# A chunked GRU over a sequence, with a residual add

A Trainium2 kernel in raw Bass, and a series of changes to it. Each change is traced through the code, then its result is given.

Time is cut into 32 blocks of four steps; a hardware loop on each compute engine runs ten rounds over three ring slots and two blocks are peeled. TensorE accumulates each gate's recurrent product in the PSUM tensors `acc` from scaled fp16 high and low halves of weights and state, and fills its idle gaps with the next block's input products in `x_acc`. ScalarE evacuates those products with their bias and applies the sigmoids and tanhs, VectorE sums the gates and forms the new state, GpSimd unscales the state and adds `x`, and SyncE moves blocks between HBM and SBUF. The weights pass through three staging buffers, two of which are views of `x_part`. Cross-engine order, and most same-engine order where data passes between instructions, comes from explicit semaphores with running counts.

## The reference

~~~python
import numpy as np
import jax
import jax.numpy as jnp
def _softmax(x, axis=-1):
    return jax.nn.softmax(x, axis=axis)
def _gelu(x):
    return jax.nn.gelu(x, approximate=True)
def _silu(x):
    return jax.nn.silu(x)
def _sigmoid(x):
    return jax.nn.sigmoid(x)
def _layernorm(x, axis=-1, eps=1e-05):
    m = jnp.mean(x, axis=axis, keepdims=True)
    v = jnp.var(x, axis=axis, keepdims=True)
    return (x - m) / jnp.sqrt(v + eps)
def _scatter_add(tgt, idx, src, axis=0):
    return tgt.at[idx].add(src)
def _segment_sum(src, seg, n):
    return jax.ops.segment_sum(src, seg, n)
kernel_name = 'mk_cond_resid_d1_seqx_r2_fb1bed'
def setup_inputs(seed: int=0):
    np.random.seed(seed)
    _w = jnp.asarray
    def _rec_inputs():
        import jax
        import jax.numpy as jnp
        _rk = jax.random.key(seed)
        x = -0.000125 + 0.9999 * jax.random.normal(jax.random.fold_in(_rk, 1), (64, 128, 512), jnp.float32)
        _lenS = 128 - jax.random.randint(jax.random.fold_in(_rk, 7), (64,), 0, max(1, 128 // 4) + 1, jnp.int32)
        _lenS2 = 128 - jax.random.randint(jax.random.fold_in(_rk, 8), (64,), 0, max(1, 128 // 4) + 1, jnp.int32)
        cond_1024 = -0.00493535 + 1.00056 * jax.random.normal(jax.random.fold_in(_rk, 11), (64, 512), jnp.float32)
        return (x, cond_1024)
    x, cond_1024 = _rec_inputs()
    def _L0_cond_setup():
        import jax, jax.numpy as jnp
        import numpy as np
        INPUT_DIM = 512
        HIDDEN_DIM = 512
        CHUNK_SIZE = 4
        def _linear_params(key, fan_in, fan_out):
            kw, kb = jax.random.split(key)
            bound = 1.0 / np.sqrt(fan_in)
            W = jax.random.uniform(kw, (fan_in, fan_out), jnp.float32, -bound, bound)
            b = jax.random.uniform(kb, (fan_out,), jnp.float32, -bound, bound)
            return (W, b)
        def _gru_forward(x, h0, Wz, bz, Wr, br, Wh, bh, Wp, bp):
            B, T, D = x.shape
            t = jnp.arange(T)
            do_prop = ((t + 1) % CHUNK_SIZE == 0) & (t < T - 1)
            xs = jnp.transpose(x, (1, 0, 2))
            def step(h, inp):
                x_t, prop = inp
                comb = jnp.concatenate([x_t, h], axis=-1)
                z = jax.nn.sigmoid(comb @ Wz + bz)
                r = jax.nn.sigmoid(comb @ Wr + br)
                comb2 = jnp.concatenate([x_t, r * h], axis=-1)
                h_cand = jnp.tanh(comb2 @ Wh + bh)
                h_new = (1.0 - z) * h + z * h_cand
                h_next = jnp.where(prop, jnp.tanh(h_new @ Wp + bp), h_new)
                return (h_next, h_new)
            _, ys = jax.lax.scan(step, h0, (xs, do_prop))
            return jnp.transpose(ys, (1, 0, 2))
        key = jax.random.key(seed)
        ks = jax.random.split(key, 6)
        x = jax.random.normal(ks[0], (64, 256, INPUT_DIM), jnp.float32)
        h0 = jax.random.normal(ks[1], (64, HIDDEN_DIM), jnp.float32)
        Wz, bz = _linear_params(ks[2], INPUT_DIM + HIDDEN_DIM, HIDDEN_DIM)
        Wr, br = _linear_params(ks[3], INPUT_DIM + HIDDEN_DIM, HIDDEN_DIM)
        Wh, bh = _linear_params(ks[4], INPUT_DIM + HIDDEN_DIM, HIDDEN_DIM)
        Wp, bp = _linear_params(ks[5], HIDDEN_DIM, HIDDEN_DIM)
        return {'x': x, 'h0': h0, 'Wz': Wz, 'bz': bz, 'Wr': Wr, 'br': br, 'Wh': Wh, 'bh': bh, 'Wp': Wp, 'bp': bp}
    _L0_cond_all = _L0_cond_setup()
    _L0_cond_in = {k: v for k, v in _L0_cond_all.items() if k in ('Wz', 'bz', 'Wr', 'br', 'Wh', 'bh', 'Wp', 'bp')}
    del _L0_cond_all
    return {'x': x, 'cond_1024': cond_1024, 'L0_cond_Wz': _L0_cond_in['Wz'], 'L0_cond_bz': _L0_cond_in['bz'], 'L0_cond_Wr': _L0_cond_in['Wr'], 'L0_cond_br': _L0_cond_in['br'], 'L0_cond_Wh': _L0_cond_in['Wh'], 'L0_cond_bh': _L0_cond_in['bh'], 'L0_cond_Wp': _L0_cond_in['Wp'], 'L0_cond_bp': _L0_cond_in['bp']}
def reference(x, cond_1024, L0_cond_Wz, L0_cond_bz, L0_cond_Wr, L0_cond_br, L0_cond_Wh, L0_cond_bh, L0_cond_Wp, L0_cond_bp):
    import jax
    import jax.numpy as jnp
    def _L0_cond_ref(x, h0, Wz, bz, Wr, br, Wh, bh, Wp, bp):
        import jax, jax.numpy as jnp
        import numpy as np
        INPUT_DIM = 512
        HIDDEN_DIM = 512
        CHUNK_SIZE = 4
        def _linear_params(key, fan_in, fan_out):
            kw, kb = jax.random.split(key)
            bound = 1.0 / np.sqrt(fan_in)
            W = jax.random.uniform(kw, (fan_in, fan_out), jnp.float32, -bound, bound)
            b = jax.random.uniform(kb, (fan_out,), jnp.float32, -bound, bound)
            return (W, b)
        def _gru_forward(x, h0, Wz, bz, Wr, br, Wh, bh, Wp, bp):
            B, T, D = x.shape
            t = jnp.arange(T)
            do_prop = ((t + 1) % CHUNK_SIZE == 0) & (t < T - 1)
            xs = jnp.transpose(x, (1, 0, 2))
            def step(h, inp):
                x_t, prop = inp
                comb = jnp.concatenate([x_t, h], axis=-1)
                z = jax.nn.sigmoid(comb @ Wz + bz)
                r = jax.nn.sigmoid(comb @ Wr + br)
                comb2 = jnp.concatenate([x_t, r * h], axis=-1)
                h_cand = jnp.tanh(comb2 @ Wh + bh)
                h_new = (1.0 - z) * h + z * h_cand
                h_next = jnp.where(prop, jnp.tanh(h_new @ Wp + bp), h_new)
                return (h_next, h_new)
            _, ys = jax.lax.scan(step, h0, (xs, do_prop))
            return jnp.transpose(ys, (1, 0, 2))
        return _gru_forward(x, h0, Wz, bz, Wr, br, Wh, bh, Wp, bp)
    x = x + _L0_cond_ref(x, cond_1024, L0_cond_Wz, L0_cond_bz, L0_cond_Wr, L0_cond_br, L0_cond_Wh, L0_cond_bh, L0_cond_Wp, L0_cond_bp)
    return x
_drawn_inputs = setup_inputs
def setup_inputs(seed=0):
    import zlib
    import numpy as np
    out = dict(_drawn_inputs(seed))
    spreads = {}
    factors = {'L0_cond_bz': 28.431,
     'L0_cond_Wr': 23.515,
     'L0_cond_br': 64.0,
     'L0_cond_bh': 4.394,
     'L0_cond_bp': 7.723}
    for name, (base, spread) in spreads.items():
        noise = np.random.default_rng([zlib.crc32(name.encode()), seed]).standard_normal(out[name].shape)
        drawn = base * np.exp(spread * noise) if base else spread * noise
        out[name] = jnp.asarray(drawn.astype(out[name].dtype))
    for name, factor in factors.items():
        out[name] = (out[name] * factor).astype(out[name].dtype)
    return out
~~~

## The kernel

This version passes the check below.

~~~python
from contextlib import ExitStack
import concourse.bass as bass
from concourse import mybir
ALU = mybir.AluOpType
ACT = mybir.ActivationFunctionType
F32 = mybir.dt.float32
F32R = mybir.dt.float32r
F16 = mybir.dt.float16
U32 = mybir.dt.uint32
AX_X = mybir.AxisListType.X
ABS_MAX = bass.bass_isa.ReduceOp.absmax
P = 128
CHUNK = 4
RING = 3
X_BANKS = 4
R, Z, C, PROP = range(4)
GATES = 3
EXP_MASK = 0x7F800000
TOP = 14
TINY = 2.0**-80
FILL = [(8, 22, 0), (8, 22, 0), (8, 22, 0), (6, 24, 24)]
def gru_kernel(nc, x, h0, wz, wr, wh, wp, biases, out):
    BLOCKS, _, KC, _, B = x.shape
    H = wp.shape[0]
    D = wr.shape[0] - H
    assert D == H == KC * P
    N = CHUNK * B
    GROUPS = GATES * KC
    PER_GROUP = 3 * KC
    assert sum(map(sum, FILL)) == GROUPS * PER_GROUP
    LOOPS = (BLOCKS - 2) // RING
    PEELED = BLOCKS - LOOPS * RING
    assert PEELED == 2
    rows = "(k p) n -> p k n"
    w_in = {R: wr[0:D, :].rearrange(rows, p=P), Z: wz[0:D, :].rearrange(rows, p=P), C: wh[0:D, :].rearrange(rows, p=P)}
    w_rec = {R: wr[D:, :].rearrange(rows, p=P), Z: wz[D:, :].rearrange(rows, p=P),
             C: wh[D:, :].rearrange(rows, p=P), PROP: wp.rearrange(rows, p=P)}
    with ExitStack() as ctx:
        def sb(name, shape, dt=F32):
            return ctx.enter_context(nc.sbuf_tensor(name, shape, dt))
        def sem(name):
            return ctx.enter_context(nc.semaphore(name))
        win_hi = [sb(f"win_hi{g}", [P, KC, H], F32R) for g in range(GATES)]
        win_lo = [sb(f"win_lo{g}", [P, KC, H], F32R) for g in range(GATES)]
        wrec_hi = [sb(f"wrec_hi{g}", [P, KC, H], F16) for g in range(4)]
        wrec_lo = [sb(f"wrec_lo{g}", [P, KC, H], F16) for g in range(4)]
        bias = sb("bias", [P, 4, KC])
        prop_bias = sb("prop_bias", [P, KC, B])
        x_blk = [sb(f"x_blk{n}", [P, KC, CHUNK, B]) for n in range(RING)]
        x_hi = [sb(f"x_hi{n}", [P, KC, N], F32R) for n in range(RING)]
        x_lo = [sb(f"x_lo{n}", [P, KC, N], F32R) for n in range(RING)]
        x_part = [sb(f"x_part{n}", [P, GATES, KC, CHUNK, B]) for n in range(RING)]
        stage = [sb("stage0", [P, KC, H])[:]] + [
            x_part[n][:, 0:2].rearrange("p g j s b -> p (g j s b)").rearrange("p (k n) -> p k n", k=KC) for n in (1, 2)]
        out_blk = [sb(f"out_blk{n}", [P, KC, CHUNK, B]) for n in range(RING)]
        h_even_odd = [sb("h_even", [P, KC, B]), sb("h_odd", [P, KC, B])]
        h_prop = sb("h_prop", [P, KC, B])
        h_split = sb("h_split", [P, KC, 2, B], F16)
        q_split = sb("q_split", [P, KC, 2, B], F16)
        p_split = sb("p_split", [P, KC, 2, B], F16)
        part = [sb(f"part{g}", [P, KC, B]) for g in range(4)]
        gate = [sb(f"gate{g}", [P, KC, B]) for g in range(4)]
        q_full = sb("q_full", [P, KC, B])
        keep = sb("keep", [P, KC, B])
        new = sb("new", [P, KC, B])
        unscaled = sb("unscaled", [P, KC, B])
        ones = new
        h_unscale_row = sb("h_unscale_row", [P, KC, B])
        HS = 4
        mag = sb("mag", [P, 5])
        mag_all = sb("mag_all", [P, 5])
        pow2 = sb("pow2", [P, 5])
        inv_pow2 = sb("inv_pow2", [P, 5])
        scale = sb("scale", [P, 5])
        unscale = sb("unscale", [P, 5])
        h_scale, h_unscale = scale[:, HS:HS + 1], unscale[:, HS:HS + 1]
        acc = [ctx.enter_context(nc.psum_tensor(f"acc{g}", [P, KC, 2, B], F32)) for g in range(4)]
        x_acc = [ctx.enter_context(nc.psum_tensor(f"x_acc{n}", [P, 2, N], F32)) for n in range(X_BANKS)]
        h0_loaded, bias_loaded = sem("h0_loaded"), sem("bias_loaded")
        w_loaded = [sem(f"w_loaded{n}") for n in range(3)]
        x_loaded = [sem(f"x_loaded{n}") for n in range(RING)]
        out_stored = [sem(f"out_stored{n}") for n in range(RING)]
        mag_ready, mag_reduced = sem("mag_ready"), sem("mag_reduced")
        scale_step, scale_ready, unscale_ready = sem("scale_step"), sem("scale_ready"), sem("unscale_ready")
        win_hi_ready, win_lo_ready = sem("win_hi_ready"), sem("win_lo_ready")
        wrec_hi_ready, wrec_lo_ready = sem("wrec_hi_ready"), sem("wrec_lo_ready")
        ones_ready, rows_ready = sem("ones_ready"), sem("rows_ready")
        x_hi_ready, x_lo_ready = sem("x_hi_ready"), sem("x_lo_ready")
        x_group_summed, x_group_out = sem("x_group_summed"), sem("x_group_out")
        product_done = [sem(f"product_done{g}") for g in range(4)]
        part_ready = [sem(f"part_ready{g}") for g in range(4)]
        gate_summed = [sem(f"gate_summed{g}") for g in range(4)]
        gate_ready = [sem(f"gate_ready{g}") for g in range(4)]
        q_hi_ready, q_full_ready, q_lo_ready = sem("q_hi_ready"), sem("q_full_ready"), sem("q_lo_ready")
        keep_ready, new_ready = sem("keep_ready"), sem("new_ready")
        h_new_ready, h_prop_ready = sem("h_new_ready"), sem("h_prop_ready")
        h_hi_ready, h_lo_ready = sem("h_hi_ready"), sem("h_lo_ready")
        p_hi_ready, p_lo_ready = sem("p_hi_ready"), sem("p_lo_ready")
        out_unscaled, out_ready = sem("out_unscaled"), sem("out_ready")
        WEIGHTS = [(0, R), (0, Z), (0, C), (1, R), (1, Z), (1, C), (1, PROP)]
        def slot(off):
            return off % RING
        def turn(i, off):
            return i + off // RING + 1
        block = ctx.enter_context(nc.Block())
        @block.sync
        def _(sp):
            def load_weight(n):
                rec, g = WEIGHTS[n]
                if n >= 3:
                    was = n - 3
                    if WEIGHTS[was][0]:
                        sp.wait_ge(wrec_hi_ready, was - 2)
                        sp.wait_ge(wrec_lo_ready, was - 2)
                    else:
                        sp.wait_ge(win_hi_ready, was + 1)
                        sp.wait_ge(win_lo_ready, was + 1)
                sp.dma_start(stage[n % 3], (w_rec if rec else w_in)[g]).then_inc(w_loaded[n % 3], 16)
            def load_x(m, n):
                sp.dma_start(x_blk[n][:], x[bass.ds(m, 1)].rearrange("m p k s b -> (m p) k s b")).then_inc(x_loaded[n], 16)
            load_x(0, 0)
            load_weight(0)
            load_weight(1)
            sp.dma_start(h_prop[:], h0).then_inc(h0_loaded, 16)
            sp.dma_start(bias[:], biases).then_inc(bias_loaded, 16)
            load_weight(2)
            load_x(1, 1)
            for n in range(3, 6):
                load_weight(n)
            load_x(2, 2)
            load_weight(6)
            def store_out(m, i, u):
                sp.wait_ge(out_ready, CHUNK * m + CHUNK)
                sp.dma_start(out[bass.ds(m, 1)].rearrange("m p k s b -> (m p) k s b"), out_blk[u][:]).then_inc(out_stored[u], 16)
            with sp.Fori(0, (BLOCKS - RING) // RING) as i:
                for u in range(RING):
                    store_out(RING * i + u, i, u)
                    load_x(RING * i + u + RING, u)
            for m in range((BLOCKS - RING) // RING * RING, BLOCKS):
                store_out(m, m // RING, m % RING)
                if m + RING < BLOCKS:
                    load_x(m + RING, m % RING)
            for n in range(RING):
                sp.wait_ge(out_stored[n], 16 * len(range(n, BLOCKS, RING)))
        @block.gpsimd
        def _(pool):
            for n, col in enumerate([HS, R, Z, C, PROP]):
                pool.wait_ge(mag_ready, n + 1)
                nc.gpsimd.partition_all_reduce(mag_all[:, col:col + 1], mag[:, col:col + 1], P, ABS_MAX).then_inc(mag_reduced, 1)
            def add_x(i, off):
                u, m = slot(off), RING * i + off
                for s in range(CHUNK):
                    t = CHUNK * m + s
                    pool.wait_ge(h_new_ready, t + 1)
                    nc.gpsimd.tensor_tensor(unscaled[:], h_even_odd[s % 2][:], h_unscale_row[:], ALU.mult).then_inc(out_unscaled, 1)
                    if s == 0:
                        pool.wait_ge(out_stored[u], 16 * (turn(i, off) - 1))
                    pool.wait_ge(out_unscaled, t + 1)
                    nc.gpsimd.tensor_tensor(out_blk[u][:, :, s, :], unscaled[:], x_blk[u][:, :, s, :], ALU.add).then_inc(out_ready, 1)
            pool.wait_ge(rows_ready, KC + 1)
            with pool.Fori(0, LOOPS) as i:
                for u in range(RING):
                    add_x(i, u)
            for u in range(PEELED):
                add_x(LOOPS, u)
        @block.scalar
        def _(act):
            def split_x(i, off, q):
                u = slot(off)
                if q == 0:
                    act.wait_ge(x_loaded[u], 16 * turn(i, off))
                nc.scalar.copy(x_hi[u][:, q, :], x_blk[u][:, q, :, :].rearrange("p s b -> p (s b)")).then_inc(x_hi_ready, 1)
            def copy_group(i, off, n):
                m, u = RING * i + off, slot(off)
                act.wait_ge(x_group_summed, GROUPS * m + n + 1)
                g, j = divmod(n, KC)
                nc.scalar.activation(x_part[u][:, g, j, :, :].rearrange("p s b -> p (s b)"), x_acc[n % X_BANKS][:, 0, :],
                                     ACT.Identity, bias=bias[:, g, j:j + 1]).then_inc(x_group_out, 1)
            for q in range(KC):
                split_x(0, 0, q)
            for n, (rec, g) in enumerate(WEIGHTS[:GATES]):
                act.wait_ge(w_loaded[n % 3], 16)
                nc.scalar.copy(win_hi[g][:], stage[n % 3]).then_inc(win_hi_ready, 1)
            act.wait_ge(bias_loaded, 16)
            def split_rec(n):
                g = WEIGHTS[n][1]
                act.wait_ge(w_loaded[n % 3], 16 * (n // 3 + 1))
                act.wait_ge(scale_ready, n - GATES + 2)
                nc.scalar.activation(wrec_hi[g][:], stage[n % 3], ACT.Copy, scale=scale[:, g:g + 1]).then_inc(wrec_hi_ready, 1)
            for n in range(4):
                copy_group(0, 0, n)
            for q in range(KC):
                split_x(0, 1, q)
            split_rec(3)
            for n in range(4, 8):
                copy_group(0, 0, n)
            split_rec(4)
            for n in range(8, 12):
                copy_group(0, 0, n)
            split_rec(5)
            split_rec(6)
            def squash(g, func, count):
                act.wait_ge(gate_summed[g], count)
                nc.scalar.activation(gate[g][:], gate[g][:], func).then_inc(gate_ready[g], 1)
            def steps(i, off, x_next=True, x_split=True):
                m = RING * i + off
                done = issued = 0
                for s in range(CHUNK):
                    t = CHUNK * m + s
                    gaps = FILL[s]
                    def copy_finished(gap):
                        nonlocal done, issued
                        issued += gaps[gap]
                        while x_next and done < issued // PER_GROUP:
                            copy_group(i, off + 1, done)
                            done += 1
                    squash(R, ACT.Sigmoid, t + 1)
                    copy_finished(0)
                    squash(Z, ACT.Sigmoid, t + 1)
                    squash(C, ACT.Tanh, t + 1)
                    if x_split:
                        split_x(i, off + 2, s)
                    copy_finished(1)
                    if s == CHUNK - 1 and x_next:
                        squash(PROP, ACT.Tanh, m + 1)
                        copy_finished(2)
            with act.Fori(0, LOOPS) as i:
                for u in range(RING):
                    steps(i, u)
            steps(LOOPS, 0, x_split=False)
            steps(LOOPS, 1, x_next=False, x_split=False)
        @block.vector
        def _(dve):
            def flat(ap):
                return ap.rearrange("p k b -> p (k b)")
            def split_x(off, n, q):
                u = slot(off)
                dve.wait_ge(x_hi_ready, n + 1)
                nc.vector.tensor_tensor(x_lo[u][:, q, :], x_blk[u][:, q, :, :].rearrange("p s b -> p (s b)"),
                                        x_hi[u][:, q, :].bitcast(F32), ALU.subtract).then_inc(x_lo_ready, 1)
            steps_done = [0]
            def small(ins):
                steps_done[0] += 1
                ins.then_inc(scale_step, 1)
                dve.wait_ge(scale_step, steps_done[0])
            def magnitude(col, src, least):
                small(nc.vector.tensor_reduce(mag[:, col:col + 1], src, AX_X, ALU.max, apply_absolute_value=True))
                nc.vector.tensor_scalar(mag[:, col:col + 1], mag[:, col:col + 1], least, None, ALU.max).then_inc(mag_ready, 1)
            def make_scale(col, n):
                one = slice(col, col + 1)
                dve.wait_ge(mag_reduced, n)
                small(nc.vector.tensor_scalar(pow2[:, one].bitcast(U32), mag_all[:, one].bitcast(U32), EXP_MASK, None,
                                              ALU.bitwise_and))
                small(nc.vector.tensor_scalar(inv_pow2[:, one].bitcast(U32), pow2[:, one].bitcast(U32), EXP_MASK, None,
                                              ALU.bitwise_xor))
                nc.vector.tensor_scalar(scale[:, one], inv_pow2[:, one], 2.0 ** (TOP - 1), None, ALU.mult).then_inc(scale_ready, 1)
                if col == HS:
                    nc.vector.tensor_scalar(unscale[:, one], pow2[:, one], 2.0**-TOP, None, ALU.mult).then_inc(unscale_ready, 1)
                    dve.wait_ge(unscale_ready, 1)
                else:
                    nc.vector.tensor_scalar(unscale[:, one], pow2[:, one], h_unscale, 2.0**-TOP, ALU.mult,
                                            ALU.mult).then_inc(unscale_ready, 1)
            for q in range(KC):
                split_x(0, q, q)
            for n in range(GATES):
                g = WEIGHTS[n][1]
                dve.wait_ge(win_hi_ready, n + 1)
                nc.vector.tensor_tensor(win_lo[g][:], stage[n % 3], win_hi[g][:].bitcast(F32), ALU.subtract).then_inc(win_lo_ready, 1)
                if n == 1:
                    dve.wait_ge(h0_loaded, 16)
                    magnitude(HS, flat(h_prop[:]), 1.0)
            make_scale(HS, 1)
            dve.wait_ge(scale_ready, 1)
            nc.vector.tensor_scalar(h_prop[:], h_prop[:], h_scale, None, ALU.mult).then_inc(h_prop_ready, 1)
            dve.wait_ge(h_prop_ready, 1)
            nc.vector.tensor_copy(h_split[:, :, 0, :], h_prop[:]).then_inc(h_hi_ready, 1)
            dve.wait_ge(h_hi_ready, 1)
            nc.vector.tensor_tensor(h_split[:, :, 1, :], h_prop[:], h_split[:, :, 0, :], ALU.subtract).then_inc(h_lo_ready, 1)
            def split_rec(n):
                g = WEIGHTS[n][1]
                dve.wait_ge(wrec_hi_ready, n - GATES + 1)
                nc.vector.scalar_tensor_tensor(out=wrec_lo[g][:].rearrange("p k n -> p (k n)"),
                                               in0=stage[n % 3].rearrange("p k n -> p (k n)"), scalar=scale[:, g:g + 1],
                                               in1=wrec_hi[g][:].rearrange("p k n -> p (k n)"), op0=ALU.mult,
                                               op1=ALU.subtract).then_inc(wrec_lo_ready, 1)
            def rec_scale(n):
                g = WEIGHTS[n][1]
                dve.wait_ge(w_loaded[n % 3], 16 * (n // 3 + 1))
                magnitude(g, stage[n % 3].rearrange("p k n -> p (k n)"), TINY)
                make_scale(g, n - GATES + 2)
            rec_scale(3)
            split_rec(3)
            for q in range(KC):
                split_x(1, KC + q, q)
            for n in range(4, 7):
                rec_scale(n)
                split_rec(n)
            dve.wait_ge(bias_loaded, 16)
            nc.vector.memset(ones[:], 1.0).then_inc(ones_ready, 1)
            dve.wait_ge(ones_ready, 1)
            for j in range(KC):
                nc.vector.tensor_scalar(prop_bias[:, j, :], ones[:, j, :], bias[:, PROP, j:j + 1], None, ALU.mult).then_inc(rows_ready, 1)
            nc.vector.tensor_scalar(h_unscale_row[:], ones[:], h_unscale, None, ALU.mult).then_inc(rows_ready, 1)
            dve.wait_ge(rows_ready, KC + 1)
            def sum_gate(g, count, added):
                dve.wait_ge(product_done[g], count)
                nc.vector.scalar_tensor_tensor(out=part[g][:], in0=acc[g][:, :, 0, :], scalar=unscale[:, g:g + 1], in1=added,
                                               op0=ALU.mult, op1=ALU.add).then_inc(part_ready[g], 1)
                dve.wait_ge(part_ready[g], count)
                nc.vector.scalar_tensor_tensor(out=gate[g][:], in0=acc[g][:, :, 1, :], scalar=unscale[:, g:g + 1], in1=part[g][:],
                                               op0=ALU.mult, op1=ALU.add).then_inc(gate_summed[g], 1)
            def steps(i, off, last=False, x_split=True):
                m, u = RING * i + off, slot(off)
                for s in range(CHUNK):
                    t = CHUNK * m + s
                    prop = s == CHUNK - 1 and not last
                    h_in = h_prop if s == 0 else h_even_odd[(s - 1) % 2]
                    h_out = h_even_odd[s % 2]
                    if s == 0:
                        dve.wait_ge(x_group_out, GROUPS * (m + 1))
                    sum_gate(R, t + 1, x_part[u][:, R, :, s, :])
                    dve.wait_ge(gate_ready[R], t + 1)
                    nc.vector.tensor_tensor(q_split[:, :, 0, :], gate[R][:], h_in[:], ALU.mult).then_inc(q_hi_ready, 1)
                    nc.vector.tensor_tensor(q_full[:], gate[R][:], h_in[:], ALU.mult).then_inc(q_full_ready, 1)
                    dve.wait_ge(q_hi_ready, t + 1)
                    dve.wait_ge(q_full_ready, t + 1)
                    nc.vector.tensor_tensor(q_split[:, :, 1, :], q_full[:], q_split[:, :, 0, :], ALU.subtract).then_inc(q_lo_ready, 1)
                    sum_gate(Z, t + 1, x_part[u][:, Z, :, s, :])
                    sum_gate(C, t + 1, x_part[u][:, C, :, s, :])
                    dve.wait_ge(gate_ready[Z], t + 1)
                    nc.vector.scalar_tensor_tensor(out=keep[:], in0=gate[Z][:], scalar=-1.0, in1=h_in[:], op0=ALU.add,
                                                   op1=ALU.mult).then_inc(keep_ready, 1)
                    dve.wait_ge(gate_ready[C], t + 1)
                    nc.vector.scalar_tensor_tensor(out=new[:], in0=gate[C][:], scalar=h_scale, in1=gate[Z][:], op0=ALU.mult,
                                                   op1=ALU.mult).then_inc(new_ready, 1)
                    dve.wait_ge(keep_ready, t + 1)
                    dve.wait_ge(new_ready, t + 1)
                    split = p_split if prop else h_split
                    hi_ready, n_hi = (p_hi_ready, m + 1) if prop else (h_hi_ready, t + 2)
                    lo_ready = p_lo_ready if prop else h_lo_ready
                    nc.vector.tensor_tensor(split[:, :, 0, :], new[:], keep[:], ALU.subtract).then_inc(hi_ready, 1)
                    dve.wait_ge(out_ready, t)
                    nc.vector.tensor_tensor(h_out[:], new[:], keep[:], ALU.subtract).then_inc(h_new_ready, 1)
                    dve.wait_ge(hi_ready, n_hi)
                    dve.wait_ge(h_new_ready, t + 1)
                    nc.vector.tensor_tensor(split[:, :, 1, :], h_out[:], split[:, :, 0, :], ALU.subtract).then_inc(lo_ready, 1)
                    if x_split:
                        split_x(off + 2, KC * (m + 2) + s, s)
                    if prop:
                        sum_gate(PROP, m + 1, prop_bias[:])
                        dve.wait_ge(gate_ready[PROP], m + 1)
                        nc.vector.tensor_scalar(h_split[:, :, 0, :], gate[PROP][:], h_scale, None, ALU.mult).then_inc(h_hi_ready, 1)
                        nc.vector.tensor_scalar(h_prop[:], gate[PROP][:], h_scale, None, ALU.mult).then_inc(h_prop_ready, 1)
                        dve.wait_ge(h_hi_ready, t + 2)
                        dve.wait_ge(h_prop_ready, m + 2)
                        nc.vector.tensor_tensor(h_split[:, :, 1, :], h_prop[:], h_split[:, :, 0, :], ALU.subtract).then_inc(h_lo_ready, 1)
            with dve.Fori(0, LOOPS) as i:
                for u in range(RING):
                    steps(i, u)
            steps(LOOPS, 0, x_split=False)
            steps(LOOPS, 1, last=True, x_split=False)
        @block.tensor
        def _(pe):
            def x_products(i, off):
                m, u = RING * i + off, slot(off)
                pe.wait_ge(x_hi_ready, KC * (m + 1))
                pe.wait_ge(x_lo_ready, KC * (m + 1))
                for n in range(GROUPS):
                    g, j = divmod(n, KC)
                    cols = slice(j * P, (j + 1) * P)
                    if not isinstance(m, int) or m * GROUPS + n >= X_BANKS:
                        pe.wait_ge(x_group_out, GROUPS * m + n + 1 - X_BANKS)
                    pairs = [(w, v, k) for k in range(KC)
                             for w, v in ((win_hi, x_hi), (win_hi, x_lo), (win_lo, x_hi))]
                    for c, (w, v, k) in enumerate(pairs):
                        mm = nc.tensor.matmul(x_acc[n % X_BANKS][:, 0, :], w[g][:, k, cols], v[u][:, k, :],
                                              start=c == 0, stop=c == PER_GROUP - 1)
                        if c == PER_GROUP - 1:
                            mm.then_inc(x_group_summed, 1)
                        yield
            def issue(products, count):
                for _ in range(count):
                    next(products)
            def recurrent(g, split, hi_ready, lo_ready, count):
                if hi_ready:
                    pe.wait_ge(hi_ready, count)
                for k in range(KC):
                    for j in range(KC):
                        nc.tensor.matmul(acc[g][:, j, 0, :], wrec_lo[g][:, k, j * P:(j + 1) * P], split[:, k, 0, :],
                                         start=k == 0 and j == 0, stop=False, skip_group_check=True)
                if lo_ready:
                    pe.wait_ge(lo_ready, count)
                for k in range(KC):
                    for j in range(KC):
                        mm = nc.tensor.matmul(acc[g][:, j, :, :].rearrange("p a b -> p (a b)"), wrec_hi[g][:, k, j * P:(j + 1) * P],
                                              split[:, k, :, :].rearrange("p a b -> p (a b)"),
                                              start=False, stop=k == KC - 1, skip_group_check=True)
                mm.then_inc(product_done[g], 1)
            first = x_products(0, 0)
            for g in range(GATES):
                pe.wait_ge(win_hi_ready, g + 1)
                pe.wait_ge(win_lo_ready, g + 1)
                issue(first, KC * PER_GROUP)
            pe.wait_ge(wrec_hi_ready, 4)
            pe.wait_ge(wrec_lo_ready, 4)
            def steps(i, off, last=False):
                m = RING * i + off
                x_next = None if last else x_products(i, off + 1)
                for s in range(CHUNK):
                    t = CHUNK * m + s
                    gaps = (0, 0, 0) if last else FILL[s]
                    recurrent(R, h_split, h_hi_ready, h_lo_ready, t + 1)
                    recurrent(Z, h_split, None, None, None)
                    issue(x_next, gaps[0])
                    recurrent(C, q_split, q_hi_ready, q_lo_ready, t + 1)
                    issue(x_next, gaps[1])
                    if s == CHUNK - 1 and not last:
                        recurrent(PROP, p_split, p_hi_ready, p_lo_ready, m + 1)
                        issue(x_next, gaps[2])
            with pe.Fori(0, LOOPS) as i:
                for u in range(RING):
                    steps(i, u)
            steps(LOOPS, 0)
            steps(LOOPS, 1, last=True)
def kernel(x, cond_1024, L0_cond_Wz, L0_cond_bz, L0_cond_Wr, L0_cond_br, L0_cond_Wh, L0_cond_bh, L0_cond_Wp, L0_cond_bp):
    import numpy as np
    import concourse.bacc as bacc
    from concourse.bass_utils import run_bass_kernel_spmd
    B, T, D = x.shape
    kc, blocks = D // P, T // CHUNK
    x = np.asarray(x)
    x_laid = x.reshape(B, blocks, CHUNK, kc, P).transpose(1, 4, 3, 2, 0)
    h0_laid = np.asarray(cond_1024).reshape(B, kc, P).transpose(2, 1, 0)
    biases = np.stack([np.asarray(b).reshape(kc, P).T for b in (L0_cond_br, L0_cond_bz, L0_cond_bh, L0_cond_bp)], axis=1)
    given = {"x": x_laid, "h0": h0_laid, "wz": L0_cond_Wz, "wr": L0_cond_Wr, "wh": L0_cond_Wh, "wp": L0_cond_Wp, "biases": biases}
    arrays = {f"{n}_dram": np.ascontiguousarray(np.asarray(a)) for n, a in given.items()}
    nc = bacc.Bacc("TRN2", target_bir_lowering=False, num_devices=1)
    args = [nc.dram_tensor(n, a.shape, mybir.dt.from_np(a.dtype), kind="ExternalInput").ap() for n, a in arrays.items()]
    out = nc.dram_tensor("out_dram", x_laid.shape, F32, kind="ExternalOutput").ap()
    gru_kernel(nc, *args, out)
    result = run_bass_kernel_spmd(nc, [arrays], core_ids=[0])
    got = result.results[0]["out_dram"]
    return np.ascontiguousarray(got.transpose(4, 0, 3, 2, 1)).reshape(B, T, D)
~~~

## The check

Each version is built for the chip and then run in the instruction-level simulator with its race detector on. The run must end, and the outputs must be finite and agree with the reference within bounds. A version can fail by a data race (a PSUM bank conflict among them), a semaphore race, a deadlock, NaN or inf, wrong values, a read of memory that it has not written, or a refusal by the build. The simulator fills memory that was never written with NaN and refuses most reads of bytes that still belong to an earlier tile.

## Change 1, to the kernel above

~~~diff
--- before.py
+++ after.py
@@ -78,8 +78,7 @@
         x_acc = [ctx.enter_context(nc.psum_tensor(f"x_acc{n}", [P, 2, N], F32)) for n in range(X_BANKS)]
         h0_loaded, bias_loaded = sem("h0_loaded"), sem("bias_loaded")
         w_loaded = [sem(f"w_loaded{n}") for n in range(3)]
-        x_loaded = [sem(f"x_loaded{n}") for n in range(RING)]
-        out_stored = [sem(f"out_stored{n}") for n in range(RING)]
+        slot_moved = [sem(f"slot_moved{n}") for n in range(RING)]
         mag_ready, mag_reduced = sem("mag_ready"), sem("mag_reduced")
         scale_step, scale_ready, unscale_ready = sem("scale_step"), sem("scale_ready"), sem("unscale_ready")
         win_hi_ready, win_lo_ready = sem("win_hi_ready"), sem("win_lo_ready")
@@ -100,8 +99,8 @@
         WEIGHTS = [(0, R), (0, Z), (0, C), (1, R), (1, Z), (1, C), (1, PROP)]
         def slot(off):
             return off % RING
-        def turn(i, off):
-            return i + off // RING + 1
+        def moved(i, off):
+            return 32 * (i + off // RING) + 16
         block = ctx.enter_context(nc.Block())
         @block.sync
         def _(sp):
@@ -117,7 +116,7 @@
                         sp.wait_ge(win_lo_ready, was + 1)
                 sp.dma_start(stage[n % 3], (w_rec if rec else w_in)[g]).then_inc(w_loaded[n % 3], 16)
             def load_x(m, n):
-                sp.dma_start(x_blk[n][:], x[bass.ds(m, 1)].rearrange("m p k s b -> (m p) k s b")).then_inc(x_loaded[n], 16)
+                sp.dma_start(x_blk[n][:], x[bass.ds(m, 1)].rearrange("m p k s b -> (m p) k s b")).then_inc(slot_moved[n], 16)
             load_x(0, 0)
             load_weight(0)
             load_weight(1)
@@ -129,19 +128,19 @@
                 load_weight(n)
             load_x(2, 2)
             load_weight(6)
-            def store_out(m, i, u):
+            def store_out(m, u):
                 sp.wait_ge(out_ready, CHUNK * m + CHUNK)
-                sp.dma_start(out[bass.ds(m, 1)].rearrange("m p k s b -> (m p) k s b"), out_blk[u][:]).then_inc(out_stored[u], 16)
+                sp.dma_start(out[bass.ds(m, 1)].rearrange("m p k s b -> (m p) k s b"), out_blk[u][:]).then_inc(slot_moved[u], 16)
             with sp.Fori(0, (BLOCKS - RING) // RING) as i:
                 for u in range(RING):
-                    store_out(RING * i + u, i, u)
+                    store_out(RING * i + u, u)
                     load_x(RING * i + u + RING, u)
             for m in range((BLOCKS - RING) // RING * RING, BLOCKS):
-                store_out(m, m // RING, m % RING)
+                store_out(m, m % RING)
                 if m + RING < BLOCKS:
                     load_x(m + RING, m % RING)
             for n in range(RING):
-                sp.wait_ge(out_stored[n], 16 * len(range(n, BLOCKS, RING)))
+                sp.wait_ge(slot_moved[n], 32 * len(range(n, BLOCKS, RING)))
         @block.gpsimd
         def _(pool):
             for n, col in enumerate([HS, R, Z, C, PROP]):
@@ -154,10 +153,12 @@
                     pool.wait_ge(h_new_ready, t + 1)
                     nc.gpsimd.tensor_tensor(unscaled[:], h_even_odd[s % 2][:], h_unscale_row[:], ALU.mult).then_inc(out_unscaled, 1)
                     if s == 0:
-                        pool.wait_ge(out_stored[u], 16 * (turn(i, off) - 1))
-                    pool.wait_ge(out_unscaled, t + 1)
+                        pool.wait_ge(slot_moved[u], moved(i, off))
+                    pool.wait_ge(out_unscaled, t + 2)
                     nc.gpsimd.tensor_tensor(out_blk[u][:, :, s, :], unscaled[:], x_blk[u][:, :, s, :], ALU.add).then_inc(out_ready, 1)
+            nc.gpsimd.memset(unscaled[:], 0.0).then_inc(out_unscaled, 1)
             pool.wait_ge(rows_ready, KC + 1)
+            pool.wait_ge(out_unscaled, 1)
             with pool.Fori(0, LOOPS) as i:
                 for u in range(RING):
                     add_x(i, u)
@@ -168,7 +169,7 @@
             def split_x(i, off, q):
                 u = slot(off)
                 if q == 0:
-                    act.wait_ge(x_loaded[u], 16 * turn(i, off))
+                    act.wait_ge(slot_moved[u], moved(i, off))
                 nc.scalar.copy(x_hi[u][:, q, :], x_blk[u][:, q, :, :].rearrange("p s b -> p (s b)")).then_inc(x_hi_ready, 1)
             def copy_group(i, off, n):
                 m, u = RING * i + off, slot(off)
@@ -339,7 +340,7 @@
                     hi_ready, n_hi = (p_hi_ready, m + 1) if prop else (h_hi_ready, t + 2)
                     lo_ready = p_lo_ready if prop else h_lo_ready
                     nc.vector.tensor_tensor(split[:, :, 0, :], new[:], keep[:], ALU.subtract).then_inc(hi_ready, 1)
-                    dve.wait_ge(out_ready, t)
+                    dve.wait_ge(out_ready, t + 1)
                     nc.vector.tensor_tensor(h_out[:], new[:], keep[:], ALU.subtract).then_inc(h_new_ready, 1)
                     dve.wait_ge(hi_ready, n_hi)
                     dve.wait_ge(h_new_ready, t + 1)
~~~

`x_loaded` and `out_stored` become one `slot_moved` semaphore per slot, a memset of `unscaled` adds one to `out_unscaled`, and GpSimd's wait on `out_unscaled` and VectorE's wait on `out_ready` rise by one. Two things are to be checked: whether every `slot_moved` threshold is reached only after the transfers it stands for, and whether `out_ready` can reach `t + 1` before VectorE increments `h_new_ready` for step `t`.

Each slot's `slot_moved` gets 16 from a load and 16 from a store. For turn k of a slot, `moved` is 32k + 16, the sum of k + 1 loads and k stores. The store of turn k is issued only after `out_ready` covers its block, and GpSimd raises that count only after its own wait on `slot_moved[u]`. No increment beyond 32k + 16 is therefore under way at that wait, so reaching it needs every one of those transfers to have landed. The first place holds. On `out_unscaled` the memset gives 1 and the multiply of step t gives t + 2, which its wait matches.

`out_ready` is incremented only by GpSimd's add, once per step. That add follows `pool.wait_ge(h_new_ready, t + 1)`. VectorE raises `h_new_ready` with the write of `h_out`, which now stands behind `dve.wait_ge(out_ready, t + 1)`.

At t = 0 VectorE waits for `out_ready` 1 and holds `h_new_ready` at 0, while GpSimd waits for `h_new_ready` 1 and holds `out_ready` at 0. The low half of the new state is never written, so TensorE stops in step 1 needing `h_lo_ready` 2 with 1 present. SyncE waits for `out_ready` 4. The run cannot end.

Verdict: it deadlocks.

Result: the version deadlocked.

~~~text
DeadlockException: Deadlock detected!
simulate(): machine quiescent with 43 timeline(s) still parked — deadlock:
  core 0 I-178: parked on SemWait { wait: SyncWait { sync_type: semaphore, id: 144, ant_name: Some("h_new_ready"), wait_mode: sem_ge_reg, wait_value: None, wait_reg: Some("Pool_tmp_175") }, receive_overhead_ns: 35 }
  core 0 I-1926: parked on DeviceAcquire { device: Engine { engine: PE, component: WAIT_STAGE }, role: OTHER, parts: DeviceParts { mask: 65535, mode: 0 } }
  core 0 I-1926: parked on SemWait { wait: SyncWait { sync_type: semaphore, id: 147, ant_name: Some("h_lo_ready"), wait_mode: sem_ge_reg, wait_value: None, wait_reg: Some("PE_tmp_1906") }, receive_overhead_ns: 29 }
  core 0 I-1927: parked on DeviceAcquire { device: Engine { engine: PE, component: WAIT_STAGE }, role: OTHER, parts: DeviceParts { mask: 65535, mode: 0 } }
[cut]
~~~

## Change 2, to the kernel above

This one passes the check and is taken as given; some later changes start from it.

~~~diff
--- before.py
+++ after.py
@@ -265,7 +265,7 @@
             for n in range(GATES):
                 g = WEIGHTS[n][1]
                 dve.wait_ge(win_hi_ready, n + 1)
-                nc.vector.tensor_tensor(win_lo[g][:], stage[n % 3], win_hi[g][:].bitcast(F32), ALU.subtract).then_inc(win_lo_ready, 1)
+                nc.vector.tensor_tensor(win_lo[g][:], stage[n % 3][:], win_hi[g][:].bitcast(F32), ALU.subtract).then_inc(win_lo_ready, 1)
                 if n == 1:
                     dve.wait_ge(h0_loaded, 16)
                     magnitude(HS, flat(h_prop[:]), 1.0)
@@ -280,7 +280,7 @@
                 g = WEIGHTS[n][1]
                 dve.wait_ge(wrec_hi_ready, n - GATES + 1)
                 nc.vector.scalar_tensor_tensor(out=wrec_lo[g][:].rearrange("p k n -> p (k n)"),
-                                               in0=stage[n % 3].rearrange("p k n -> p (k n)"), scalar=scale[:, g:g + 1],
+                                               in0=stage[n % 3][:].rearrange("p k n -> p (k n)"), scalar=scale[:, g:g + 1],
                                                in1=wrec_hi[g][:].rearrange("p k n -> p (k n)"), op0=ALU.mult,
                                                op1=ALU.subtract).then_inc(wrec_lo_ready, 1)
             def rec_scale(n):
~~~

## Change 3, to the kernel above

~~~diff
--- before.py
+++ after.py
@@ -152,7 +152,7 @@
                 for s in range(CHUNK):
                     t = CHUNK * m + s
                     pool.wait_ge(h_new_ready, t + 1)
-                    nc.gpsimd.tensor_tensor(unscaled[:], h_even_odd[s % 2][:], h_unscale_row[:], ALU.mult).then_inc(out_unscaled, 1)
+                    nc.gpsimd.tensor_scalar(unscaled[:], h_even_odd[s % 2][:], h_unscale, None, ALU.mult).then_inc(out_unscaled, 1)
                     if s == 0:
                         pool.wait_ge(out_stored[u], 16 * (turn(i, off) - 1))
                     pool.wait_ge(out_unscaled, t + 1)
~~~

The GpSimd multiply that writes `unscaled` becomes a `tensor_scalar` taking the per-partition operand `h_unscale` in place of the tensor `h_unscale_row`. Two things are to be checked: whether the wait on `rows_ready` orders the VectorE write of `h_unscale` before GpSimd reads it, and whether `h_unscale` gives every element of a partition the factor that `h_unscale_row` held.

`h_unscale` is `unscale[:, HS:HS + 1]`, column 4. VectorE writes it once, in `make_scale(HS, 1)`, and then executes `dve.wait_ge(unscale_ready, 1)`, so the write is complete before VectorE goes on. Far later in the same program come the four `prop_bias` writes and the write of `h_unscale_row`, each adding 1 to `rows_ready`. GpSimd enters its loop only after `pool.wait_ge(rows_ready, KC + 1)`, a count of 5, which includes the increment of the instruction that itself read `h_unscale`. The other `make_scale` calls write columns 0 to 3 of `unscale`, so column 4 stays fixed while GpSimd reads it at every step.

`h_unscale_row` was made by multiplying `ones`, filled with 1.0, by `h_unscale` as a per-partition scalar. Each of the 4·64 elements in a partition therefore held exactly that partition's `h_unscale`. The new `tensor_scalar` multiplies the same `h_even_odd[s % 2][:]` by the same [128, 1] value, so every product is equal. The operands all lie in SBUF, which GpSimd can reach, and `out_unscaled` still rises by 1 per step.

Verdict: it passes the check.

Result: the version passed the check.

## Change 4, on top of change 2

~~~diff
--- before.py
+++ after.py
@@ -40,6 +40,7 @@
             return ctx.enter_context(nc.sbuf_tensor(name, shape, dt))
         def sem(name):
             return ctx.enter_context(nc.semaphore(name))
+        stage = [sb(f"stage{n}", [P, KC, H]) for n in range(3)]
         win_hi = [sb(f"win_hi{g}", [P, KC, H], F32R) for g in range(GATES)]
         win_lo = [sb(f"win_lo{g}", [P, KC, H], F32R) for g in range(GATES)]
         wrec_hi = [sb(f"wrec_hi{g}", [P, KC, H], F16) for g in range(4)]
@@ -50,8 +51,6 @@
         x_hi = [sb(f"x_hi{n}", [P, KC, N], F32R) for n in range(RING)]
         x_lo = [sb(f"x_lo{n}", [P, KC, N], F32R) for n in range(RING)]
         x_part = [sb(f"x_part{n}", [P, GATES, KC, CHUNK, B]) for n in range(RING)]
-        stage = [sb("stage0", [P, KC, H])[:]] + [
-            x_part[n][:, 0:2].rearrange("p g j s b -> p (g j s b)").rearrange("p (k n) -> p k n", k=KC) for n in (1, 2)]
         out_blk = [sb(f"out_blk{n}", [P, KC, CHUNK, B]) for n in range(RING)]
         h_even_odd = [sb("h_even", [P, KC, B]), sb("h_odd", [P, KC, B])]
         h_prop = sb("h_prop", [P, KC, B])
@@ -64,7 +63,7 @@
         keep = sb("keep", [P, KC, B])
         new = sb("new", [P, KC, B])
         unscaled = sb("unscaled", [P, KC, B])
-        ones = new
+        ones = sb("ones", [P, KC, B])
         h_unscale_row = sb("h_unscale_row", [P, KC, B])
         HS = 4
         mag = sb("mag", [P, 5])
@@ -115,7 +114,7 @@
                     else:
                         sp.wait_ge(win_hi_ready, was + 1)
                         sp.wait_ge(win_lo_ready, was + 1)
-                sp.dma_start(stage[n % 3], (w_rec if rec else w_in)[g]).then_inc(w_loaded[n % 3], 16)
+                sp.dma_start(stage[n % 3][:], (w_rec if rec else w_in)[g]).then_inc(w_loaded[n % 3], 16)
             def load_x(m, n):
                 sp.dma_start(x_blk[n][:], x[bass.ds(m, 1)].rearrange("m p k s b -> (m p) k s b")).then_inc(x_loaded[n], 16)
             load_x(0, 0)
@@ -180,13 +179,13 @@
                 split_x(0, 0, q)
             for n, (rec, g) in enumerate(WEIGHTS[:GATES]):
                 act.wait_ge(w_loaded[n % 3], 16)
-                nc.scalar.copy(win_hi[g][:], stage[n % 3]).then_inc(win_hi_ready, 1)
+                nc.scalar.copy(win_hi[g][:], stage[n % 3][:]).then_inc(win_hi_ready, 1)
             act.wait_ge(bias_loaded, 16)
             def split_rec(n):
                 g = WEIGHTS[n][1]
                 act.wait_ge(w_loaded[n % 3], 16 * (n // 3 + 1))
                 act.wait_ge(scale_ready, n - GATES + 2)
-                nc.scalar.activation(wrec_hi[g][:], stage[n % 3], ACT.Copy, scale=scale[:, g:g + 1]).then_inc(wrec_hi_ready, 1)
+                nc.scalar.activation(wrec_hi[g][:], stage[n % 3][:], ACT.Copy, scale=scale[:, g:g + 1]).then_inc(wrec_hi_ready, 1)
             for n in range(4):
                 copy_group(0, 0, n)
             for q in range(KC):
@@ -286,7 +285,7 @@
             def rec_scale(n):
                 g = WEIGHTS[n][1]
                 dve.wait_ge(w_loaded[n % 3], 16 * (n // 3 + 1))
-                magnitude(g, stage[n % 3].rearrange("p k n -> p (k n)"), TINY)
+                magnitude(g, stage[n % 3][:].rearrange("p k n -> p (k n)"), TINY)
                 make_scale(g, n - GATES + 2)
             rec_scale(3)
             split_rec(3)
~~~

The three `stage` entries become tensors of their own instead of one tensor plus views of `x_part`, `ones` gets its own tensor, and the remaining uses of `stage` gain `[:]`. Two things are to be checked: whether all SBUF tensors together fit in the usable bytes of a partition, and whether the waits in `load_weight` keep each `stage` buffer unchanged until its readers have finished.

The allocations run in the order of the `sb` calls. Per partition, the three `stage` tensors take 24576 bytes, the six `win` tensors 49152 and the eight `wrec` tensors 32768. `bias` and `prop_bias` take 1088, the twelve tensors of `x_blk`, `x_hi`, `x_lo` and `out_blk` 49152, and `x_part` 36864. The states take 3072, the three splits 3072, `part` and `gate` 8192, and `q_full`, `keep`, `new` and `unscaled` 4096. The sum is 212032.

The Trainium skill, on its page "SBUF — State Buffer", gives a partition 224 KiB less 16 KiB of descriptor scratch: 208 KiB, or 212992 bytes. At most 960 remain when `ones = sb("ones", [P, KC, B])` asks for 4·64·4 = 1024. `h_unscale_row` would lack room too, but its line comes later.

The second place holds. Loads 3, 4 and 5 wait for `win_hi_ready` and `win_lo_ready` at 1, 2 and 3, and load 6 waits for both `wrec` counts at 1, so each buffer outlives its readers. That order never comes into play, because the build stops at the allocation of `ones`, before any engine program is written.

Verdict: the build refuses it.

Result: the version was refused by the build.

~~~text
AssertionError: ran out of SBUF while allocating tensor ones (dt.float32[128, 4, 64]); need 1024B, have 800B (base=228544, top=229344)
  line 439, in kernel: gru_kernel(nc, *args, out)
  line 66, in gru_kernel: ones = sb("ones", [P, KC, B])
  line 40, in sb: return ctx.enter_context(nc.sbuf_tensor(name, shape, dt))
~~~

## Change 5, to the kernel above

~~~diff
--- before.py
+++ after.py
@@ -78,8 +78,7 @@
         x_acc = [ctx.enter_context(nc.psum_tensor(f"x_acc{n}", [P, 2, N], F32)) for n in range(X_BANKS)]
         h0_loaded, bias_loaded = sem("h0_loaded"), sem("bias_loaded")
         w_loaded = [sem(f"w_loaded{n}") for n in range(3)]
-        x_loaded = [sem(f"x_loaded{n}") for n in range(RING)]
-        out_stored = [sem(f"out_stored{n}") for n in range(RING)]
+        slot_moved = [sem(f"slot_moved{n}") for n in range(RING)]
         mag_ready, mag_reduced = sem("mag_ready"), sem("mag_reduced")
         scale_step, scale_ready, unscale_ready = sem("scale_step"), sem("scale_ready"), sem("unscale_ready")
         win_hi_ready, win_lo_ready = sem("win_hi_ready"), sem("win_lo_ready")
@@ -100,8 +99,8 @@
         WEIGHTS = [(0, R), (0, Z), (0, C), (1, R), (1, Z), (1, C), (1, PROP)]
         def slot(off):
             return off % RING
-        def turn(i, off):
-            return i + off // RING + 1
+        def moved(i, off):
+            return 32 * (i + off // RING) + 16
         block = ctx.enter_context(nc.Block())
         @block.sync
         def _(sp):
@@ -117,7 +116,7 @@
                         sp.wait_ge(win_lo_ready, was + 1)
                 sp.dma_start(stage[n % 3], (w_rec if rec else w_in)[g]).then_inc(w_loaded[n % 3], 16)
             def load_x(m, n):
-                sp.dma_start(x_blk[n][:], x[bass.ds(m, 1)].rearrange("m p k s b -> (m p) k s b")).then_inc(x_loaded[n], 16)
+                sp.dma_start(x_blk[n][:], x[bass.ds(m, 1)].rearrange("m p k s b -> (m p) k s b")).then_inc(slot_moved[n], 16)
             load_x(0, 0)
             load_weight(0)
             load_weight(1)
@@ -129,19 +128,19 @@
                 load_weight(n)
             load_x(2, 2)
             load_weight(6)
-            def store_out(m, i, u):
-                sp.wait_ge(out_ready, CHUNK * m + CHUNK)
-                sp.dma_start(out[bass.ds(m, 1)].rearrange("m p k s b -> (m p) k s b"), out_blk[u][:]).then_inc(out_stored[u], 16)
+            def store_out(m, u):
+                sp.wait_ge(out_ready, CHUNK * m + CHUNK + 1)
+                sp.dma_start(out[bass.ds(m, 1)].rearrange("m p k s b -> (m p) k s b"), out_blk[u][:]).then_inc(slot_moved[u], 16)
             with sp.Fori(0, (BLOCKS - RING) // RING) as i:
                 for u in range(RING):
-                    store_out(RING * i + u, i, u)
+                    store_out(RING * i + u, u)
                     load_x(RING * i + u + RING, u)
             for m in range((BLOCKS - RING) // RING * RING, BLOCKS):
-                store_out(m, m // RING, m % RING)
+                store_out(m, m % RING)
                 if m + RING < BLOCKS:
                     load_x(m + RING, m % RING)
             for n in range(RING):
-                sp.wait_ge(out_stored[n], 16 * len(range(n, BLOCKS, RING)))
+                sp.wait_ge(slot_moved[n], 32 * len(range(n, BLOCKS, RING)))
         @block.gpsimd
         def _(pool):
             for n, col in enumerate([HS, R, Z, C, PROP]):
@@ -154,10 +153,12 @@
                     pool.wait_ge(h_new_ready, t + 1)
                     nc.gpsimd.tensor_tensor(unscaled[:], h_even_odd[s % 2][:], h_unscale_row[:], ALU.mult).then_inc(out_unscaled, 1)
                     if s == 0:
-                        pool.wait_ge(out_stored[u], 16 * (turn(i, off) - 1))
+                        pool.wait_ge(slot_moved[u], moved(i, off))
                     pool.wait_ge(out_unscaled, t + 1)
                     nc.gpsimd.tensor_tensor(out_blk[u][:, :, s, :], unscaled[:], x_blk[u][:, :, s, :], ALU.add).then_inc(out_ready, 1)
+            nc.gpsimd.memset(unscaled[:], 0.0).then_inc(out_ready, 1)
             pool.wait_ge(rows_ready, KC + 1)
+            pool.wait_ge(out_ready, 1)
             with pool.Fori(0, LOOPS) as i:
                 for u in range(RING):
                     add_x(i, u)
@@ -168,7 +169,7 @@
             def split_x(i, off, q):
                 u = slot(off)
                 if q == 0:
-                    act.wait_ge(x_loaded[u], 16 * turn(i, off))
+                    act.wait_ge(slot_moved[u], moved(i, off))
                 nc.scalar.copy(x_hi[u][:, q, :], x_blk[u][:, q, :, :].rearrange("p s b -> p (s b)")).then_inc(x_hi_ready, 1)
             def copy_group(i, off, n):
                 m, u = RING * i + off, slot(off)
@@ -339,7 +340,7 @@
                     hi_ready, n_hi = (p_hi_ready, m + 1) if prop else (h_hi_ready, t + 2)
                     lo_ready = p_lo_ready if prop else h_lo_ready
                     nc.vector.tensor_tensor(split[:, :, 0, :], new[:], keep[:], ALU.subtract).then_inc(hi_ready, 1)
-                    dve.wait_ge(out_ready, t)
+                    dve.wait_ge(out_unscaled, t + 1)
                     nc.vector.tensor_tensor(h_out[:], new[:], keep[:], ALU.subtract).then_inc(h_new_ready, 1)
                     dve.wait_ge(hi_ready, n_hi)
                     dve.wait_ge(h_new_ready, t + 1)
~~~

`x_loaded` and `out_stored` merge into `slot_moved`, a memset of `unscaled` adds one to `out_ready`, `store_out` waits for one more, and VectorE's wait before writing `h_out` moves to `out_unscaled`. Two things are to be checked: whether `out_unscaled` can reach `t + 1` before `h_new_ready` reaches `t + 1`, and whether each `slot_moved` threshold implies that the load or store it guards has landed.

`out_unscaled` has one source here, GpSimd's multiply in `add_x`, since the memset adds its 1 to `out_ready`. The multiply of step t stands behind `pool.wait_ge(h_new_ready, t + 1)`. `h_new_ready` is incremented by VectorE's write of `h_out`, and directly before that write stands `dve.wait_ge(out_unscaled, t + 1)`.

At t = 0 VectorE has written the high half of the split and waits for `out_unscaled` 1, which is 0. GpSimd has passed `rows_ready` and `out_ready` 1 and waits for `h_new_ready` 1, which is 0. Each count is raised only by the instruction behind the other's wait. The low half of the new state stays unwritten, so TensorE stops at step 1 needing `h_lo_ready` 2 with 1 present. SyncE waits for `out_ready` 5 and has only the memset's 1.

The second place holds. `moved` gives 32k + 16 for turn k, the total of k + 1 loads and k stores at 16 each, and the slot's next store is issued only after GpSimd has passed that wait. The threshold therefore needs every transfer landed. The circle between VectorE and GpSimd remains, and the run cannot end.

Verdict: it deadlocks.

Result: the version deadlocked.

~~~text
DeadlockException: Deadlock detected!
simulate(): machine quiescent with 43 timeline(s) still parked — deadlock:
  core 0 I-178: parked on SemWait { wait: SyncWait { sync_type: semaphore, id: 144, ant_name: Some("h_new_ready"), wait_mode: sem_ge_reg, wait_value: None, wait_reg: Some("Pool_tmp_175") }, receive_overhead_ns: 35 }
  core 0 I-1920: parked on DeviceAcquire { device: Engine { engine: PE, component: WAIT_STAGE }, role: OTHER, parts: DeviceParts { mask: 65535, mode: 0 } }
  core 0 I-1920: parked on SemWait { wait: SyncWait { sync_type: semaphore, id: 147, ant_name: Some("h_lo_ready"), wait_mode: sem_ge_reg, wait_value: None, wait_reg: Some("PE_tmp_1900") }, receive_overhead_ns: 29 }
  core 0 I-1921: parked on DeviceAcquire { device: Engine { engine: PE, component: WAIT_STAGE }, role: OTHER, parts: DeviceParts { mask: 65535, mode: 0 } }
[cut]
~~~

## Change 6, on top of change 2

~~~diff
--- before.py
+++ after.py
@@ -40,6 +40,7 @@
             return ctx.enter_context(nc.sbuf_tensor(name, shape, dt))
         def sem(name):
             return ctx.enter_context(nc.semaphore(name))
+        stage = [sb(f"stage{n}", [P, KC, H]) for n in range(3)]
         win_hi = [sb(f"win_hi{g}", [P, KC, H], F32R) for g in range(GATES)]
         win_lo = [sb(f"win_lo{g}", [P, KC, H], F32R) for g in range(GATES)]
         wrec_hi = [sb(f"wrec_hi{g}", [P, KC, H], F16) for g in range(4)]
@@ -50,8 +51,6 @@
         x_hi = [sb(f"x_hi{n}", [P, KC, N], F32R) for n in range(RING)]
         x_lo = [sb(f"x_lo{n}", [P, KC, N], F32R) for n in range(RING)]
         x_part = [sb(f"x_part{n}", [P, GATES, KC, CHUNK, B]) for n in range(RING)]
-        stage = [sb("stage0", [P, KC, H])[:]] + [
-            x_part[n][:, 0:2].rearrange("p g j s b -> p (g j s b)").rearrange("p (k n) -> p k n", k=KC) for n in (1, 2)]
         out_blk = [sb(f"out_blk{n}", [P, KC, CHUNK, B]) for n in range(RING)]
         h_even_odd = [sb("h_even", [P, KC, B]), sb("h_odd", [P, KC, B])]
         h_prop = sb("h_prop", [P, KC, B])
@@ -115,7 +114,7 @@
                     else:
                         sp.wait_ge(win_hi_ready, was + 1)
                         sp.wait_ge(win_lo_ready, was + 1)
-                sp.dma_start(stage[n % 3], (w_rec if rec else w_in)[g]).then_inc(w_loaded[n % 3], 16)
+                sp.dma_start(stage[n % 3][:], (w_rec if rec else w_in)[g]).then_inc(w_loaded[n % 3], 16)
             def load_x(m, n):
                 sp.dma_start(x_blk[n][:], x[bass.ds(m, 1)].rearrange("m p k s b -> (m p) k s b")).then_inc(x_loaded[n], 16)
             load_x(0, 0)
@@ -180,13 +179,13 @@
                 split_x(0, 0, q)
             for n, (rec, g) in enumerate(WEIGHTS[:GATES]):
                 act.wait_ge(w_loaded[n % 3], 16)
-                nc.scalar.copy(win_hi[g][:], stage[n % 3]).then_inc(win_hi_ready, 1)
+                nc.scalar.copy(win_hi[g][:], stage[n % 3][:]).then_inc(win_hi_ready, 1)
             act.wait_ge(bias_loaded, 16)
             def split_rec(n):
                 g = WEIGHTS[n][1]
                 act.wait_ge(w_loaded[n % 3], 16 * (n // 3 + 1))
                 act.wait_ge(scale_ready, n - GATES + 2)
-                nc.scalar.activation(wrec_hi[g][:], stage[n % 3], ACT.Copy, scale=scale[:, g:g + 1]).then_inc(wrec_hi_ready, 1)
+                nc.scalar.activation(wrec_hi[g][:], stage[n % 3][:], ACT.Copy, scale=scale[:, g:g + 1]).then_inc(wrec_hi_ready, 1)
             for n in range(4):
                 copy_group(0, 0, n)
             for q in range(KC):
@@ -286,7 +285,7 @@
             def rec_scale(n):
                 g = WEIGHTS[n][1]
                 dve.wait_ge(w_loaded[n % 3], 16 * (n // 3 + 1))
-                magnitude(g, stage[n % 3].rearrange("p k n -> p (k n)"), TINY)
+                magnitude(g, stage[n % 3][:].rearrange("p k n -> p (k n)"), TINY)
                 make_scale(g, n - GATES + 2)
             rec_scale(3)
             split_rec(3)
~~~

`stage` becomes three separate tensors rather than one tensor and two views of `x_part`, and its remaining uses gain `[:]`; `ones` still shares `new`. Two things are to be checked: whether each `stage` buffer is reloaded only after the `win_hi`, `win_lo` or recurrent readers of its previous weight are done, and whether the SBUF allocations together stay within the usable bytes per partition.

`load_weight` sends n to `stage[n % 3]` and from n = 3 waits on the readers of weight n − 3. For n = 3, 4, 5 it needs `win_hi_ready` and `win_lo_ready` at 1, 2, 3, the counts that the ScalarE copy and the VectorE subtraction of that weight produce. For n = 6 it needs both `wrec` counts at 1; VectorE's `magnitude` read of the same weight comes earlier and is awaited through `scale_step`. Each buffer is reloaded after its readers, so the first place holds.

The bytes per partition, in allocation order, are: `stage` 24576, `win` 49152, `wrec` 32768, `bias` with `prop_bias` 1088, `x_blk`, `x_hi` and `x_lo` 36864, `x_part` 36864, `out_blk` 12288, states 3072, splits 3072, `part` and `gate` 8192, then `q_full`, `keep`, `new` and `unscaled` 4096. That makes 212032.

`ones = new` allocates nothing, so `h_unscale_row` is next with 4·64·4 = 1024, for 213056. The Trainium skill's page "SBUF — State Buffer" leaves 224 − 16 = 208 KiB, or 212992 bytes. The request exceeds that by at least 64 bytes, and the build stops at `h_unscale_row`.

Verdict: the build refuses it.

Result: the version was refused by the build.

~~~text
AssertionError: ran out of SBUF while allocating tensor h_unscale_row (dt.float32[128, 4, 64]); need 1024B, have 800B (base=228544, top=229344)
  line 439, in kernel: gru_kernel(nc, *args, out)
  line 67, in gru_kernel: h_unscale_row = sb("h_unscale_row", [P, KC, B])
  line 40, in sb: return ctx.enter_context(nc.sbuf_tensor(name, shape, dt))
~~~
